# A change to a kernel

A Trainium2 kernel in raw Bass. Each change is traced through the code before it is run; then its result is given, and at the end why.

## The inputs

From the reference program:

~~~python
kernel_name = 'mk_hybrid_d1_jaxref_r8_d96b87'
~~~

The reference program's inputs, by name, type and shape:

~~~text
L0_attn_a_x: float32 [8, 256, 128]
L0_attn_a_Wq: float32 [128, 128]
L0_attn_a_gq: float32 [128]
L0_attn_a_bq: float32 [128]
L0_attn_a_mq: float32 [128]
L0_attn_a_vq: float32 [128]
L0_attn_a_Wk: float32 [128, 128]
L0_attn_a_gk: float32 [128]
L0_attn_a_bk: float32 [128]
L0_attn_a_mk: float32 [128]
L0_attn_a_vk: float32 [128]
L0_attn_a_Wv: float32 [128, 128]
L0_attn_a_gv: float32 [128]
L0_attn_a_bv: float32 [128]
L0_attn_a_mv: float32 [128]
L0_attn_a_vv: float32 [128]
L0_attn_a_Wo: float32 [128, 128]
L0_attn_a_bo: float32 [128]
L0_attn_b_Wq: float32 [16, 128, 64]
L0_attn_b_Wk: float32 [16, 128, 64]
L0_attn_b_Wv: float32 [16, 128, 64]
L0_attn_b_Wo: float32 [16, 64, 128]
L0_attn_b_bq: float32 [16, 64]
L0_attn_b_bk: float32 [16, 64]
L0_attn_b_bv: float32 [16, 64]
L0_attn_b_bo: float32 [128]
L0_ffn_w_gate: int32 [384, 128]
L0_ffn_w_up: int32 [384, 128]
L0_ffn_w_down: int32 [128, 384]
~~~

## The kernel

This version passes the check below.

~~~python
from contextlib import ExitStack
import concourse.bass as bass
from concourse import mybir
P = 128
ALU = mybir.AluOpType
ACT = mybir.ActivationFunctionType
F32 = mybir.dt.float32
F32R = mybir.dt.float32r
I32 = mybir.dt.int32
B, N, D = 8, 256, 128
H, A = 16, 64
F = 384
T = N // P
FC = F // P
U = H // 2
LAST = B * U
LAG = 2
SC = N + P
HALF = 512
HALVES = (slice(0, A), slice(A, P))
EPS = 1e-5
W_SCALE = 1.0 / 127.0
SCORE_SCALE = A ** -0.5
A_STDP, W_OFF, INV_TAU = 0.9, 0.9, 2.0
BIG = 1e30
HEADS = {
    "PE": {"qk": -1.278, "scores": 0.0, "transposes": 2.693, "sum": 3.069},
    "ACT": {"exp1": 0.39, "exp0": 0.465, "pt0": 2.199, "z": 2.767},
    "DVE": {"qk": -1.106, "mask": 0.271, "inverse": 1.471, "pt1": 2.768},
    "POOL": {"norm": 3.377},
}
JOBS = {
    "PE": {"lntA": -13.279, "qkv1": -11.912, "qkv0": -11.79, "qkv2": -11.621, "mean": -11.189, "vwo": -10.379, "aout": -8.824,
           "lntF": -7.173, "gF2": -6.912, "gF0": -6.231, "gF1": -5.901, "dnF": -4.868, "lntB": -2.081, "v1": -0.598, "v0": 2.174,
           "v2": 2.54, "v3": 5.174, "out1": 11.339, "out0": 11.606, "lntP": 15.151, "gP0": 15.974, "gP1": 17.023, "gP2": 19.248,
           "dnP": 22.701},
    "ACT": {"lntA": -13.676, "qkv1": -12.132, "qkv0": -12.082, "qkv2": -11.911, "dist": -11.122, "vwo": -9.804, "lntF": -7.757,
            "gF2": -7.358, "gF1": -6.484, "gF0": -5.949, "lntB": -2.593, "v1": -1.024, "v0": 1.872, "v2": 2.838, "v3": 5.325,
            "lntP": 14.668, "gP0": 15.543, "gP1": 17.278, "gP2": 19.168},
    "DVE": {"lnsA": -17.445, "lntA": -13.062, "mean": -11.026, "sign": -10.221, "aout": -8.363, "lnsF": -8.221, "lntF": -6.887,
            "gF2": -5.959, "gF1": -5.688, "gF0": -5.336, "dnF": -4.681, "lnsB": -4.289, "lntB": -1.706, "out1": 11.28, "out0": 11.876,
            "lnsP": 12.736, "lntP": 15.51, "gP0": 16.543, "gP1": 18.175, "gP2": 19.143, "dnP": 22.856},
    "POOL": {"lnsA": -13.523, "sv": -10.311, "stdp": -8.267, "lnsF": -6.527, "lnsB": -2.301, "bo": 8.947, "lnsP": 16.052},
}
ONCE = {
    "PE": {"bo": -7.196},
    "ACT": {"w0": -19.802, "w1": -17.798, "w3": -14.741, "w5": -10.773, "w2": -5.195, "w4": -4.286},
    "DVE": {"bv": -12.471, "bo": -6.68},
    "POOL": {"w0": -22.399, "w1": -12.777, "w2": -2.943, "w3": -1.872, "w4": 0.687, "w5": 2.435},
}
BANK = {"qk": 0, "lntA": 3, "qkv0": 0, "qkv1": 1, "qkv2": 3, "mean": 2, "vwo": 1, "aout": 2, "lntF": 2, "gF0": 2, "gF1": 3, "gF2": 1,
        "dnF": 2, "lntB": 2, "v0": 0, "v1": 1, "v2": 1, "v3": 3, "bo": 3, "out0": 1, "out1": 3, "lntP": 3, "gP0": 2, "gP1": 3, "gP2": 0,
        "dnP": 3}
EARLY = ("lnsA", "lntA", "qkv0", "qkv1", "qkv2", "sv", "mean", "dist", "sign", "stdp", "vwo", "aout", "lnsF", "lntF", "gF0", "gF1", "gF2", "dnF")
START = [0, 7.97, 16.07, 24.07, 32.01, 40.05, 48.03, 56.07]
def order(engine):
    steps = []
    for name, at in HEADS[engine].items():
        steps += [((m | 1 if name == "sum" else m) + at, name, m) for m in range(LAST)]
    for name, at in JOBS[engine].items():
        steps += [((START[b] if name in EARLY else U * b) + at, name, b) for b in range(B)]
    for name, at in ONCE[engine].items():
        steps.append((at, name, 0))
    return [(name, n) for _, name, n in sorted(steps)]
def bank_turns():
    turns, count = {}, [0] * 4
    for name, n in order("PE"):
        if name in BANK:
            count[BANK[name]] += 1
            turns[name, n] = count[BANK[name]]
    return turns
def build(nc, x_d, wa_d, ga_d, woa_d, boa_d, wqkv_d, wo_d, bqk_d, bv_d, bo_d, wg_d, wu_d, wd_d, out_d):
    x_view = x_d.rearrange("(t p) d -> p t d", p=P)
    out_view = out_d.rearrange("(t p) d -> p t d", p=P)
    turns = bank_turns()
    with ExitStack() as ctx:
        def sb(name, shape, dt=F32):
            return ctx.enter_context(nc.sbuf_tensor(name, shape, dt))
        def sem(name):
            return ctx.enter_context(nc.semaphore(name))
        wa = sb("wa", [P, 3, D])
        wa_hi, wa_lo = sb("wa_hi", [P, 3, D], F32R), sb("wa_lo", [P, 3, D], F32R)
        ga = sb("ga", [P, 4, 3])
        ga_scale, ga_bias, ga_rs, ga_tmp = sb("ga_scale", [P, 3]), sb("ga_bias", [P, 3]), sb("ga_rs", [P, 3]), sb("ga_tmp", [P, 3])
        woa, boa = sb("woa", [P, D]), sb("boa", [P, D])
        wqkv = sb("wqkv", [P, 3, H * A])
        wqkv_hi, wqkv_lo = sb("wqkv_hi", [P, 3, H * A], F32R), sb("wqkv_lo", [P, 3, H * A], F32R)
        wo, bqk, bv = sb("wo", [P, U, D]), sb("bqk", [P, U, 2]), sb("bv", [P, U])
        bo, bv_all, bo_all = sb("bo", [P, D]), sb("bv_all", [P, U, P]), sb("bo_all", [P, D])
        wg_i, wu_i, wd_i = sb("wg_i", [P, F], I32), sb("wu_i", [P, F], I32), sb("wd_i", [P, FC, D], I32)
        wg, wu, wd = sb("wg", [P, F], F32R), sb("wu", [P, F], F32R), sb("wd", [P, FC, D])
        ident = sb("ident", [P, P])
        mask = sb("mask", [P, N])
        mean_w = sb("mean_w", [P, P])
        minus_half = sb("minus_half", [P, T])
        warm = sb("warm", [P, 1])
        x = sb("x", [P, B * T, D])
        stats, mv, rstd, xn = ({k: sb(f"{n}_{k}", [P, T, w]) for k in "AFBP"} for n, w in (("stats", 6), ("mv", 2), ("rstd", 1), ("xn", D)))
        var = {k: sb(f"var_{k}", [P, T]) for k in "AFBP"}
        xt_hi, xt_lo = ({k: sb(f"{n}_{k}", [P, N], F32R) for k in "AFP"} for n in ("xt_hi", "xt_lo"))
        rt_hi, rt_lo = sb("rt_hi", [P, 2, N], F32R), sb("rt_lo", [P, 2, N], F32R)
        t_qkv = sb("t_qkv", [P, 3, N])
        sv, tq, ntk, vwo = sb("sv", [P, N]), sb("tq", [P, N]), sb("ntk", [P, T]), sb("vwo", [P, T, D])
        dist, expd, less, signed, stdp = (sb(n, [P, T, N]) for n in ("dist", "expd", "less", "signed", "stdp"))
        xb = sb("xb", [P, T, D])
        gate_t, gated, hid = ({k: sb(f"{n}_{k}", [P, FC, N]) for k in "FP"} for n in ("gate_t", "gated", "hid"))
        qk = sb("qk", [P, 3, 2, N])
        v = sb("v", [P, 2, T, H * A])
        neg_s = sb("neg_s", [P, 2, 2, SC])
        neg_max, row_sum, row_inv = sb("neg_max", [P, 4, 4]), sb("row_sum", [P, 4, 4]), sb("row_inv", [P, 4, 4])
        prob = sb("prob", [P, 3, 2, SC])
        prob_t = sb("prob_t", [P, 4, 2, SC])
        zt = sb("zt", [P, 2, U, N])
        bank = [ctx.enter_context(nc.psum_tensor(f"bank{i}", [P, 512], F32)) for i in range(8)]
        ring, z_ps, G = bank[0:3], bank[3], bank[4:8]
        ld_x = [sem(f"ld_x{b}") for b in range(B)]
        ld_o, ld_a, ld_f, ld_w, ld_b = (sem(n) for n in ("ld_o", "ld_a", "ld_f", "ld_w", "ld_b"))
        consts = sem("consts")
        consts_in = sem("consts_in")
        wa_ready, ga_v, ga_pow, ga_ready, wf_ready = sem("wa_ready"), sem("ga_v"), sem("ga_pow"), sem("ga_ready"), sem("wf_ready")
        w_hi, w_lo, bv_s = [sem(f"w_hi{i}") for i in range(6)], [sem(f"w_lo{i}") for i in range(6)], sem("bv_s")
        link_s, pool_link = sem("link"), sem("pool_link")
        var_s, rstd_s, xn_s = ({k: sem(f"{n}_{k}") for k in "AFBP"} for n in ("var_s", "rstd_s", "xn_s"))
        hi_s = {k: sem(f"hi_s_{k}") for k in "AFBP"}
        g_full, g_free = [sem(f"g_full{i}") for i in range(4)], [sem(f"g_free{i}") for i in range(4)]
        sv_s, less_s, dist_s, exp_s, sign_s, stdp_s, xb_s, xbo_s = (sem(n) for n in
            ("sv_s", "less_s", "dist_s", "exp_s", "sign_s", "stdp_s", "xb_s", "xbo_s"))
        gate_s = {k: [sem(f"gate_s_{k}{c}") for c in range(FC)] for k in "FP"}
        s_full, s_masked, p_inv, p_norm = sem("s_full"), sem("s_masked"), sem("p_inv"), sem("p_norm")
        p_exp = [sem("p_exp0"), sem("p_exp1")]
        pt_full, pt_sb_a, pt_sb_b, pv_done, z_sb = (sem(n) for n in ("pt_full", "pt_sb_a", "pt_sb_b", "pv_done", "z_sb"))
        stored = sem("stored")
        def full(eng, job, n):
            eng.wait_ge(g_full[BANK[job]], turns[job, n])
        def freed(eng, job, n):
            eng.wait_ge(g_free[BANK[job]], turns[job, n])
        def home(job):
            return G[BANK[job]], g_full[BANK[job]], g_free[BANK[job]]
        def s_bank(m, e):
            return ring[(4 * m + e) % 3]
        def t_bank(m, e):
            return ring[(4 * (m + LAG) + 2 + e) % 3]
        def queries(m, h):
            return prob_t[:, m % 4, :, :].rearrange("p e (j s) -> p (e j) s", s=P)[:, :, HALVES[h]]
        block = ctx.enter_context(nc.Block())
        @block.sync
        def _(sp):
            sp.dma_start(x[:, 0:T, :], x_view[:, 0:T, :]).then_inc(ld_x[0], 16)
            for dst, src in ((ga, ga_d), (wa, wa_d)):
                sp.dma_start(dst[:], src).then_inc(ld_a, 16)
            for dst, src in ((woa, woa_d), (boa, boa_d)):
                sp.dma_start(dst[:], src).then_inc(ld_o, 16)
            for dst, src in ((wg_i, wg_d), (wu_i, wu_d), (wd_i, wd_d)):
                sp.dma_start(dst[:], src).then_inc(ld_f, 16)
            for b in range(1, B):
                sp.dma_start(x[:, b * T:(b + 1) * T, :], x_view[:, b * T:(b + 1) * T, :]).then_inc(ld_x[b], 16)
            for dst, src in ((bqk, bqk_d), (wo, wo_d), (bv, bv_d), (bo, bo_d)):
                sp.dma_start(dst[:], src).then_inc(ld_b, 16)
            for b in range(B):
                freed(sp, "dnP", b)
                sp.dma_start(out_view[:, b * T:(b + 1) * T, :], x[:, b * T:(b + 1) * T, :]).then_inc(stored, 16)
            sp.wait_ge(stored, 16 * B)
        @block.tensor
        def _(pe):
            def split3(out, w_hi_ap, w_lo_ap, r_hi_ap, r_lo_ap):
                nc.tensor.matmul(out, w_hi_ap, r_hi_ap, start=True, stop=False)
                nc.tensor.matmul(out, w_lo_ap, r_hi_ap, start=False, stop=False)
                return nc.tensor.matmul(out, w_hi_ap, r_lo_ap, start=False, stop=True)
            def take(job, n):
                if turns[job, n] > 1:
                    pe.wait_ge(g_free[BANK[job]], turns[job, n] - 1)
            def side(job, b):
                out, done, _ = home(job)
                if job.startswith("lnt"):
                    k = job[3]
                    if job == "lntA" and b == 0:
                        pe.wait_ge(consts, 1)
                    pe.wait_ge(xn_s[k], b + 1)
                    take(job, b)
                    for j in range(T):
                        last = nc.tensor.transpose(out[:, j * P:(j + 1) * P], xn[k][:, j, :], ident[:])
                    last.then_inc(done, 1)
                elif job.startswith("qkv"):
                    w = int(job[3])
                    if b == 0:
                        pe.wait_ge(wa_ready, 1)
                    freed(pe, "lntA", b)
                    take(job, b)
                    split3(out[:, 0:N], wa_hi[:, w, :], wa_lo[:, w, :], xt_hi["A"][:], xt_lo["A"][:]).then_inc(done, 1)
                elif job == "mean":
                    freed(pe, "qkv0", b)
                    freed(pe, "qkv1", b)
                    take(job, b)
                    nc.tensor.matmul(out[:, 0:N], mean_w[:], t_qkv[:, 0, :], start=True, stop=True)
                    for j in range(T):
                        last = nc.tensor.matmul(out[:, N + j:N + j + 1], t_qkv[:, 1, j * P:(j + 1) * P], mean_w[:, 0:1], start=True, stop=True)
                    last.then_inc(done, 1)
                elif job == "vwo":
                    if b == 0:
                        pe.wait_ge(ld_o, 32)
                    pe.wait_ge(sv_s, b + 1)
                    take(job, b)
                    for j in range(T):
                        last = nc.tensor.matmul(out[:, j * D:(j + 1) * D], sv[:, j * P:(j + 1) * P], woa[:], start=True, stop=True)
                    last.then_inc(done, 1)
                elif job == "aout":
                    freed(pe, "vwo", b)
                    pe.wait_ge(stdp_s, b + 1)
                    take(job, b)
                    for q in range(T):
                        for k in range(T):
                            last = nc.tensor.matmul(out[:, q * D:(q + 1) * D], stdp[:, k, q * P:(q + 1) * P], vwo[:, k, :],
                                                    start=(k == 0), stop=(k == T - 1))
                    last.then_inc(done, 1)
                elif job[0] == "g":
                    k, c = job[1], int(job[2])
                    if b == 0:
                        pe.wait_ge(wf_ready, 1)
                    freed(pe, f"lnt{k}", b)
                    cs = slice(c * P, (c + 1) * P)
                    take(job, b)
                    for w, cols in ((wg, slice(0, N)), (wu, slice(N, 2 * N))):
                        nc.tensor.matmul(out[:, cols], w[:, cs], xt_hi[k][:], start=True, stop=False)
                        last = nc.tensor.matmul(out[:, cols], w[:, cs], xt_lo[k][:], start=False, stop=True)
                    last.then_inc(done, 1)
                elif job in ("dnF", "dnP"):
                    k = job[2]
                    for c in range(FC):
                        freed(pe, f"g{k}{c}", b)
                    take(job, b)
                    for j in range(T):
                        for c in range(FC):
                            last = nc.tensor.matmul(out[:, j * D:(j + 1) * D], hid[k][:, c, j * P:(j + 1) * P], wd[:, c, :],
                                                    start=(c == 0), stop=(c == FC - 1))
                    last.then_inc(done, 1)
                elif job == "bo":
                    pe.wait_ge(bv_s, 1)
                    take(job, b)
                    for u in range(U):
                        last = nc.tensor.matmul(out[:, 0:D], bv_all[:, u, :], wo[:, u, :], start=(u == 0), stop=(u == U - 1))
                    last.then_inc(done, 1)
                elif job in ("out0", "out1"):
                    j = int(job[3])
                    pe.wait_ge(z_sb, U // 2 * (b + 1))
                    take(job, b)
                    for u in range(U):
                        last = nc.tensor.matmul(out[:, 0:D], zt[:, b % 2, u, j * P:(j + 1) * P], wo[:, u, :], start=(u == 0), stop=(u == U - 1))
                    last.then_inc(done, 1)
                elif job[0] == "v":
                    g, j = divmod(int(job[1]), T)
                    freed(pe, "lntB", b)
                    if b == 0:
                        pe.wait_ge(w_lo[4 + g], 1)
                    take(job, b)
                    hs = slice(g * HALF, (g + 1) * HALF)
                    js = slice(j * P, (j + 1) * P)
                    split3(out[:], rt_hi[:, b % 2, js], rt_lo[:, b % 2, js], wqkv_hi[:, 2, hs], wqkv_lo[:, 2, hs]).then_inc(done, 1)
            def projections(m):
                b, u = divmod(m, U)
                W, done, _ = home("qk")
                if u == 0:
                    freed(pe, "lntB", b)
                if m in (0, U // 2):
                    pe.wait_ge(w_lo[m // (U // 2)], 1)
                    pe.wait_ge(w_lo[2 + m // (U // 2)], 1)
                take("qk", m)
                us = slice(u * P, (u + 1) * P)
                for w in range(2):
                    last = split3(W[:, w * N:(w + 1) * N], wqkv_hi[:, w, us], wqkv_lo[:, w, us], rt_hi[:, b % 2, :], rt_lo[:, b % 2, :])
                last.then_inc(done, 1)
            def scores(m):
                freed(pe, "qk", m)
                if m:
                    pe.wait_ge(s_masked, 2 * m)
                if m > LAG:
                    pe.wait_ge(pt_sb_a, m - LAG)
                r = m % 3
                for e, half in enumerate(HALVES):
                    nc.tensor.matmul(s_bank(m, e)[:, 0:P], qk[half, r, 0, 0:P], qk[half, r, 1, 0:P], start=True, stop=True)
                for e, half in enumerate(HALVES):
                    nc.tensor.matmul(s_bank(m, e)[:, P:SC], qk[half, r, 0, P:N], qk[half, r, 1, :], start=True, stop=True).then_inc(s_full, 1)
            def transposes(m):
                pe.wait_ge(p_norm, 2 * m + 2)
                if m:
                    pe.wait_ge(pt_sb_b, m)
                if m + LAG < LAST:
                    pe.wait_ge(s_masked, 2 * (m + LAG) + 1)
                for e in range(2):
                    for j in range(3):
                        for h, half in enumerate(HALVES):
                            at = (3 * e + j) * A
                            last = nc.tensor.transpose(t_bank(m, h)[:, at:at + A], prob[half, m % 3, e, j * P:(j + 1) * P], ident[half, half])
                            if e == 1 and j == 2:
                                last.then_inc(pt_full, 1)
            def weighted_sum(m):
                b, u = divmod(m, U)
                pe.wait_ge(pt_sb_a, m + 1)
                pe.wait_ge(pt_sb_b, m + 1)
                if u == 0:
                    freed(pe, "v0", b)
                    freed(pe, "v1", b)
                if u == U // 2:
                    freed(pe, "v2", b)
                    freed(pe, "v3", b)
                if m % 2 == 0 and m:
                    pe.wait_ge(z_sb, m // 2)
                t = m % 2 * N
                for k, cols in ((0, slice(0, N)), (1, slice(N, SC))):
                    for e, half in enumerate(HALVES):
                        h = 2 * u + e
                        last = nc.tensor.matmul(z_ps[half, t + k * P:t + N], v[:, b % 2, k, h * A:(h + 1) * A], prob_t[:, m % 4, e, cols],
                                                start=(k == 0), stop=(k == 1), skip_group_check=True)
                last.then_inc(pv_done, 1)
            steps = {"scores": scores, "transposes": transposes, "qk": projections, "sum": weighted_sum}
            for name, n in order("PE"):
                if name in steps:
                    steps[name](n)
                else:
                    side(name, n)
        @block.scalar
        def _(act):
            for w in range(3):
                act.dma_start(wqkv[:, w, :], wqkv_d[:, w, :]).then_inc(ld_w, 16)
            act.wait_ge(consts_in, 4)
            nc.scalar.activation(warm[:], minus_half[:, 0:1], ACT.Tanh)
            def side(job, b):
                if job.startswith("lnt"):
                    k = job[3]
                    full(act, job, b)
                    src = home(job)[0]
                    if k == "A" and b:
                        for w in range(3):
                            full(act, f"qkv{w}", b - 1)
                    if k in "FP" and b:
                        for c in range(FC):
                            full(act, f"g{k}{c}", b - 1)
                    if k == "B" and b >= 2:
                        for c in range(2 * T):
                            full(act, f"v{c}", b - 2)
                        full(act, "qk", U * (b - 1) - 1)
                    dst = rt_hi[:, b % 2, :] if k == "B" else xt_hi[k][:]
                    nc.scalar.activation(dst, src[:, 0:N], ACT.Copy).then_inc(hi_s[k], 1)
                elif job.startswith("qkv"):
                    w = int(job[3])
                    src, _, free = home(job)
                    if b == 0:
                        act.wait_ge(ga_ready, 1)
                    full(act, job, b)
                    if w < 2 and b:
                        full(act, "mean", b - 1)
                    if w == 2 and b:
                        act.wait_ge(sv_s, b)
                    nc.scalar.activation(t_qkv[:, w, :], src[:, 0:N], ACT.Tanh, bias=ga_bias[:, w:w + 1], scale=ga_scale[:, w:w + 1]).then_inc(free, 1)
                elif job == "vwo":
                    src, _, free = home(job)
                    full(act, job, b)
                    if b:
                        full(act, "aout", b - 1)
                    nc.scalar.activation(vwo[:], src[:, 0:N].rearrange("p (j d) -> p j d", d=D), ACT.Copy).then_inc(free, 1)
                elif job[0] == "g":
                    k, c = job[1], int(job[2])
                    full(act, job, b)
                    if b:
                        freed(act, f"g{k}{c}", b - 1)
                    nc.scalar.activation(gate_t[k][:, c, :], home(job)[0][:, 0:N], ACT.Tanh, scale=0.5 * W_SCALE).then_inc(gate_s[k][c], 1)
                elif job in ("v0", "v1", "v2", "v3"):
                    g, j = divmod(int(job[1]), T)
                    src, _, free = home(job)
                    full(act, job, b)
                    if b >= 2:
                        act.wait_ge(pv_done, U * (b - 1))
                    nc.scalar.activation(v[:, b % 2, j, g * HALF:(g + 1) * HALF], src[:], ACT.Copy).then_inc(free, 1)
                elif job[0] == "w" and job != "vwo":
                    i = int(job[1])
                    act.wait_ge(ld_w, 48)
                    ws = slice(i % 2 * HALF, (i % 2 + 1) * HALF)
                    nc.scalar.activation(wqkv_hi[:, i // 2, ws], wqkv[:, i // 2, ws], ACT.Copy).then_inc(w_hi[i], 1)
                elif job == "dist":
                    freed(act, "mean", b)
                    if b:
                        act.wait_ge(sign_s, b)
                    for j in range(T):
                        last = nc.scalar.activation(dist[:, j, :], tq[:], ACT.Abs, bias=ntk[:, j:j + 1])
                    last.then_inc(dist_s, 1)
                    act.wait_ge(dist_s, b + 1)
                    nc.scalar.activation(expd[:], dist[:], ACT.Exp, scale=-INV_TAU).then_inc(exp_s, 1)
            def exp(m, e):
                r, q = m % 3, m % 4
                act.wait_ge(s_masked, 2 * m + e + 1)
                if m >= 3:
                    act.wait_ge(pt_full, 2 * (m - 2))
                if m >= 4:
                    act.wait_ge(p_inv, m - 3)
                nc.scalar.activation(prob[:, r, e, 0:P], neg_s[:, m % 2, e, 0:P], ACT.Exp, bias=neg_max[:, q, 2 * e:2 * e + 1], scale=-1.0,
                                     accum_out=row_sum[:, q, 2 * e:2 * e + 1])
                nc.scalar.activation(prob[:, r, e, P:SC], neg_s[:, m % 2, e, P:SC], ACT.Exp, bias=neg_max[:, q, 2 * e + 1:2 * e + 2], scale=-1.0,
                                     accum_out=row_sum[:, q, 2 * e + 1:2 * e + 2]).then_inc(p_exp[e], 1)
            def pt_evac(m):
                act.wait_ge(pt_full, 2 * m + 1)
                if m >= 4:
                    act.wait_ge(pv_done, m - 3)
                nc.scalar.activation(queries(m, 0), t_bank(m, 0)[:, 0:SC].rearrange("p (k s) -> p k s", s=A), ACT.Copy).then_inc(pt_sb_a, 1)
            def z_evac(m):
                b, u = divmod(m, U)
                act.wait_ge(pv_done, m + 1)
                if b >= 2:
                    full(act, "out0", b - 2)
                    full(act, "out1", b - 2)
                nc.scalar.activation(zt[:, b % 2, u - 1:u + 1, :], z_ps[:].rearrange("p (u s) -> p u s", s=N), ACT.Copy).then_inc(z_sb, 1)
            for name, n in order("ACT"):
                if name in ("exp0", "exp1"):
                    exp(n, int(name[3]))
                elif name == "pt0":
                    pt_evac(n)
                elif name == "z":
                    if n % 2:
                        z_evac(n)
                else:
                    side(name, n)
        @block.vector
        def _(dve):
            links = [0]
            def link(ins):
                ins.then_inc(link_s, 1)
                links[0] += 1
                dve.wait_ge(link_s, links[0])
            def side(job, b):
                ts = slice(b * T, (b + 1) * T)
                if job.startswith("lns"):
                    k = job[3]
                    if k == "A":
                        dve.wait_ge(ld_x[b], 16)
                    elif k == "P":
                        freed(dve, "out0", b)
                        freed(dve, "out1", b)
                    else:
                        freed(dve, {"F": "aout", "B": "dnF"}[k], b)
                    for j in range(T):
                        last = nc.vector.bn_stats(stats[k][:, j, :], x[:, b * T + j, :])
                    link(last)
                    if b:
                        dve.wait_ge(xn_s[k], b)
                    for j in range(T):
                        last = nc.vector.bn_aggr(mv[k][:, j, :], stats[k][:, j, :])
                    link(last)
                    nc.vector.tensor_scalar(var[k][:], mv[k][:, :, 1], EPS, None, ALU.add).then_inc(var_s[k], 1)
                    if k == "A" and b == 0:
                        dve.wait_ge(ld_a, 32)
                        link(nc.vector.tensor_copy(wa_hi[:], wa[:]))
                        nc.vector.tensor_tensor(wa_lo[:], wa[:], wa_hi[:].bitcast(F32), ALU.subtract).then_inc(wa_ready, 1)
                        nc.vector.tensor_scalar(ga_tmp[:], ga[:, 3, :], EPS, None, ALU.add).then_inc(ga_v, 1)
                        dve.wait_ge(ga_pow, 1)
                        link(nc.vector.scalar_tensor_tensor(ga_scale[:], ga_rs[:], 2.0, ga[:, 0, :], ALU.mult, ALU.mult))
                        link(nc.vector.tensor_tensor(ga_tmp[:], ga[:, 2, :], ga_scale[:], ALU.mult))
                        link(nc.vector.scalar_tensor_tensor(ga_bias[:], ga[:, 1, :], 2.0, ga_tmp[:], ALU.mult, ALU.subtract))
                        nc.vector.tensor_scalar(ga_bias[:], ga_bias[:], -2.0, None, ALU.add).then_inc(ga_ready, 1)
                elif job == "mean":
                    src, _, free = home(job)
                    full(dve, job, b)
                    if b:
                        dve.wait_ge(exp_s, b)
                    nc.vector.tensor_scalar(tq[:], src[:, 0:N], 0.5, None, ALU.add)
                    nc.vector.tensor_scalar(ntk[:], src[:, N:N + T], 0.5, -1.0, ALU.add, ALU.mult).then_inc(free, 1)
                    freed(dve, job, b)
                    for j in range(T):
                        last = nc.vector.tensor_scalar(less[:, j, :], tq[:], ntk[:, j:j + 1], 0.0, ALU.add, ALU.is_lt)
                    last.then_inc(less_s, 1)
                    if b == 0:
                        dve.wait_ge(ld_f, 48)
                        nc.vector.tensor_copy(wg[:], wg_i[:])
                        nc.vector.tensor_copy(wu[:], wu_i[:])
                        nc.vector.tensor_copy(wd[:], wd_i[:]).then_inc(wf_ready, 1)
                elif job == "aout":
                    src, _, free = home(job)
                    full(dve, job, b)
                    dve.wait_ge(xb_s, b + 1)
                    nc.vector.tensor_tensor(x[:, ts, :], src[:, 0:N].rearrange("p (j d) -> p j d", d=D), xb[:], ALU.add).then_inc(free, 1)
                elif job in ("dnF", "dnP"):
                    src, _, free = home(job)
                    full(dve, job, b)
                    nc.vector.scalar_tensor_tensor(x[:, ts, :], src[:, 0:N].rearrange("p (j d) -> p j d", d=D), 0.5 * W_SCALE ** 3, x[:, ts, :],
                                                   ALU.mult, ALU.add).then_inc(free, 1)
                elif job in ("out0", "out1"):
                    j = b * T + int(job[3])
                    src, _, free = home(job)
                    full(dve, job, b)
                    dve.wait_ge(xbo_s, b + 1)
                    nc.vector.tensor_tensor(x[:, j, :], src[:, 0:D], x[:, j, :], ALU.add).then_inc(free, 1)
                elif job == "bv":
                    dve.wait_ge(ld_b, 64)
                    nc.vector.tensor_copy(bv_all[:], bv[:].unsqueeze(2).to_broadcast([P, U, P])).then_inc(bv_s, 1)
                elif job == "bo":
                    src, _, free = home(job)
                    full(dve, job, b)
                    nc.vector.tensor_tensor(bo_all[:], src[:, 0:D], bo[:], ALU.add).then_inc(free, 1)
                elif job.startswith("lnt"):
                    k = job[3]
                    src, _, free = home(job)
                    dve.wait_ge(hi_s[k], b + 1)
                    hi, lo = (rt_hi[:, b % 2, :], rt_lo[:, b % 2, :]) if k == "B" else (xt_hi[k][:], xt_lo[k][:])
                    nc.vector.tensor_tensor(lo, src[:, 0:N], hi.bitcast(F32), ALU.subtract).then_inc(free, 1)
                elif job[0] == "g":
                    k, c = job[1], int(job[2])
                    src, _, free = home(job)
                    dve.wait_ge(gate_s[k][c], b + 1)
                    link(nc.vector.scalar_tensor_tensor(gated[k][:, c, :], gate_t[k][:, c, :], 1.0, src[:, 0:N], ALU.add, ALU.mult))
                    if b:
                        full(dve, f"dn{k}", b - 1)
                    nc.vector.tensor_tensor(hid[k][:, c, :], gated[k][:, c, :], src[:, N:2 * N], ALU.mult).then_inc(free, 1)
                elif job == "sign":
                    dve.wait_ge(less_s, b + 1)
                    dve.wait_ge(exp_s, b + 1)
                    if b:
                        dve.wait_ge(stdp_s, b)
                    nc.vector.scalar_tensor_tensor(signed[:], less[:], -0.5, expd[:], ALU.add, ALU.mult).then_inc(sign_s, 1)
            def mask_max(m):
                q = m % 4
                for e in range(2):
                    S = s_bank(m, e)
                    dve.wait_ge(s_full, 2 * m + e + 1)
                    if m >= 2:
                        dve.wait_ge(p_exp[e], m - 1)
                    nc.vector.tensor_tensor_reduce(out=neg_s[:, m % 2, e, 0:P], in0=S[:, 0:P], in1=mask[:, P:N], scale=-SCORE_SCALE, scalar=3e38,
                                                   op0=ALU.add, op1=ALU.min, accum_out=neg_max[:, q, 2 * e:2 * e + 1])
                    nc.vector.tensor_tensor_reduce(out=neg_s[:, m % 2, e, P:SC], in0=S[:, P:SC], in1=mask[:], scale=-SCORE_SCALE, scalar=3e38,
                                                   op0=ALU.add, op1=ALU.min, accum_out=neg_max[:, q, 2 * e + 1:2 * e + 2]).then_inc(s_masked, 1)
            def pt_evac(m):
                dve.wait_ge(pt_full, 2 * m + 2)
                if m >= 4:
                    dve.wait_ge(pv_done, m - 3)
                nc.vector.tensor_copy(queries(m, 1), t_bank(m, 1)[:, 0:SC].rearrange("p (k s) -> p k s", s=A)).then_inc(pt_sb_b, 1)
            def inverse(m):
                dve.wait_ge(p_exp[0], m + 1)
                dve.wait_ge(p_exp[1], m + 1)
                if m >= 4:
                    dve.wait_ge(p_norm, 2 * (m - 3))
                nc.vector.reciprocal(row_inv[:, m % 4, :], row_sum[:, m % 4, :]).then_inc(p_inv, 1)
            def projected(m):
                u = m % U
                if m == 0:
                    dve.wait_ge(ld_b, 64)
                W, _, free = home("qk")
                full(dve, "qk", m)
                if m >= 3:
                    dve.wait_ge(s_full, 2 * (m - 2))
                nc.vector.tensor_tensor(qk[:, m % 3, :, :], W[:].rearrange("p (w s) -> p w s", s=N),
                                        bqk[:, u, :].unsqueeze(2).to_broadcast([P, 2, N]), ALU.add).then_inc(free, 1)
            steps = {"mask": mask_max, "inverse": inverse, "pt1": pt_evac, "qk": projected}
            for name, n in order("DVE"):
                if name == "mask" and n == 0:
                    dve.wait_ge(consts, 2)
                if name in steps:
                    steps[name](n)
                else:
                    side(name, n)
        @block.gpsimd
        def _(pool):
            nc.gpsimd.memset(ident[:], 0.0).then_inc(consts_in, 1)
            nc.gpsimd.memset(mask[:], 0.0).then_inc(consts_in, 1)
            nc.gpsimd.memset(mean_w[:], -0.5 / D).then_inc(consts_in, 1)
            nc.gpsimd.memset(minus_half[:], -0.5).then_inc(consts_in, 1)
            pool.wait_ge(consts_in, 4)
            nc.gpsimd.affine_select(out=ident[:], in_=ident[:], compare_op=ALU.not_equal, fill=1.0, base=0,
                                    pattern=[[-1, P]], channel_multiplier=1).then_inc(consts, 1)
            nc.gpsimd.affine_select(out=mask[:, P:N], in_=mask[:, P:N], compare_op=ALU.is_ge, fill=-BIG, base=0,
                                    pattern=[[-1, P]], channel_multiplier=1).then_inc(consts, 1)
            def side(job, b):
                ts = slice(b * T, (b + 1) * T)
                if job.startswith("lns"):
                    k = job[3]
                    pool.wait_ge(var_s[k], b + 1)
                    nc.gpsimd.tensor_tensor(rstd[k][:, :, 0], var[k][:], minus_half[:], ALU.pow).then_inc(rstd_s[k], 1)
                    pool.wait_ge(rstd_s[k], b + 1)
                    if b:
                        full(pool, f"lnt{k}", b - 1)
                    for j in range(T):
                        last = nc.gpsimd.tensor_scalar(xn[k][:, j, :], x[:, b * T + j, :], mv[k][:, j, 0:1], rstd[k][:, j, :], ALU.subtract, ALU.mult)
                    last.then_inc(xn_s[k], 1)
                    if k == "A" and b == 0:
                        pool.wait_ge(ga_v, 1)
                        nc.gpsimd.tensor_tensor(ga_rs[:], ga_tmp[:], minus_half[:, 0:1].to_broadcast([P, 3]), ALU.pow).then_inc(ga_pow, 1)
                    if k == "A":
                        if b == 0:
                            pool.wait_ge(ld_o, 32)
                        if b:
                            freed(pool, "aout", b - 1)
                        nc.gpsimd.tensor_tensor(xb[:], x[:, ts, :], boa[:].unsqueeze(1).to_broadcast([P, T, D]), ALU.add).then_inc(xb_s, 1)
                elif job == "bo":
                    if b == 0:
                        freed(pool, "bo", 0)
                    pool.wait_ge(xn_s["B"], b + 1)
                    nc.gpsimd.tensor_tensor(x[:, ts, :], x[:, ts, :], bo_all[:].unsqueeze(1).to_broadcast([P, T, D]), ALU.add).then_inc(xbo_s, 1)
                elif job == "sv":
                    freed(pool, "qkv2", b)
                    if b:
                        full(pool, "vwo", b - 1)
                    nc.gpsimd.tensor_scalar(sv[:], t_qkv[:, 2, :], 0.5, 0.5, ALU.mult, ALU.add).then_inc(sv_s, 1)
                elif job[0] == "w":
                    i = int(job[1])
                    pool.wait_ge(w_hi[i], 1)
                    ws = slice(i % 2 * HALF, (i % 2 + 1) * HALF)
                    nc.gpsimd.tensor_tensor(wqkv_lo[:, i // 2, ws], wqkv[:, i // 2, ws], wqkv_hi[:, i // 2, ws].bitcast(F32), ALU.subtract).then_inc(w_lo[i], 1)
                elif job == "stdp":
                    pool.wait_ge(sign_s, b + 1)
                    if b:
                        full(pool, "aout", b - 1)
                    nc.gpsimd.tensor_scalar(stdp[:], signed[:], 2.0 * A_STDP, W_OFF, ALU.mult, ALU.add).then_inc(stdp_s, 1)
            def normalise(m):
                pool.wait_ge(p_inv, m + 1)
                for j, cols in ((0, slice(0, P)), (1, slice(P, SC))):
                    pr = prob[:, m % 3, :, cols]
                    inv = row_inv[:, m % 4, j::2].unsqueeze(2).to_broadcast([P, 2, cols.stop - cols.start])
                    nc.gpsimd.tensor_tensor(pr, pr, inv, ALU.mult).then_inc(p_norm, 1)
            for name, n in order("POOL"):
                if name == "norm":
                    normalise(n)
                else:
                    side(name, n)
def kernel(**inputs):
    import numpy as np
    import concourse.bacc as bacc
    from concourse.bass_utils import run_bass_kernel_spmd
    a = {k.removeprefix("L0_"): np.asarray(v) for k, v in inputs.items()}
    x = a["attn_a_x"]
    def head_pairs(w):
        return w.reshape(H // 2, P, D).transpose(1, 0, 2)
    arrays = {
        "x": x.reshape(B * N, D),
        "wa": np.stack([a[f"attn_a_W{c}"] for c in "qkv"], 1),
        "ga": np.stack([np.stack([a[f"attn_a_{n}{c}"] for c in "qkv"], 1) for n in "gbmv"], 1),
        "woa": a["attn_a_Wo"],
        "boa": np.tile(a["attn_a_bo"][None, :], (P, 1)),
        "wqkv": np.stack([a[f"attn_b_W{c}"].transpose(1, 0, 2).reshape(D, H * A) for c in "qkv"], 1),
        "wo": head_pairs(a["attn_b_Wo"]),
        "bqk": np.stack([a[f"attn_b_b{c}"].reshape(H // 2, P).T for c in "qk"], 2),
        "bv": a["attn_b_bv"].reshape(H // 2, P).T,
        "bo": np.tile(a["attn_b_bo"][None, :], (P, 1)),
        "wg": a["ffn_w_gate"].T,
        "wu": a["ffn_w_up"].T,
        "wd": a["ffn_w_down"].T.reshape(FC, P, D).transpose(1, 0, 2),
    }
    arrays = {f"{k}_in": np.ascontiguousarray(v) for k, v in arrays.items()}
    nc = bacc.Bacc("TRN2", target_bir_lowering=False, num_devices=1)
    args = [nc.dram_tensor(k, v.shape, mybir.dt.from_np(v.dtype), kind="ExternalInput").ap() for k, v in arrays.items()]
    out = nc.dram_tensor("out", (B * N, D), F32, kind="ExternalOutput").ap()
    build(nc, *args, out)
    r = run_bass_kernel_spmd(nc, [arrays], core_ids=[0])
    return r.results[0]["out"].reshape(x.shape)
~~~

## The check

Each version is built for the chip and then run in the instruction-level simulator with its race detector on. The run must end, and the outputs must be finite and agree with the reference within bounds. A version can fail by a data race, a semaphore race, a deadlock, NaN or inf, wrong values, a read of memory that it has not written, or a refusal by the build. The simulator fills memory that was never written with NaN and refuses most reads of bytes that still belong to an earlier tile.

## Change 1, to the kernel above

~~~diff
--- before.py
+++ after.py
@@ -14,7 +14,6 @@
 FC = F // P
 U = H // 2
 LAST = B * U
-LAG = 2
 SC = N + P
 HALF = 512
 HALVES = (slice(0, A), slice(A, P))
@@ -24,39 +23,36 @@
 A_STDP, W_OFF, INV_TAU = 0.9, 0.9, 2.0
 BIG = 1e30
 HEADS = {
-    "PE": {"qk": -1.278, "scores": 0.0, "transposes": 2.693, "sum": 3.069},
-    "ACT": {"exp1": 0.39, "exp0": 0.465, "pt0": 2.199, "z": 2.767},
-    "DVE": {"qk": -1.106, "mask": 0.271, "inverse": 1.471, "pt1": 2.768},
-    "POOL": {"norm": 3.377},
+    "PE": {"scores": 0.0, "transposes": 2.4, "qk": -1.5, "sum": 2.9},
+    "ACT": {"exp0": 0.1, "exp1": 0.5, "pt0": 2.4, "z": 2.95},
+    "DVE": {"mask": 0.1, "inverse": 1.0, "pt1": 2.4, "qk": -1.45},
+    "POOL": {"norm": 1.1},
 }
 JOBS = {
-    "PE": {"lntA": -13.279, "qkv1": -11.912, "qkv0": -11.79, "qkv2": -11.621, "mean": -11.189, "vwo": -10.379, "aout": -8.824,
-           "lntF": -7.173, "gF2": -6.912, "gF0": -6.231, "gF1": -5.901, "dnF": -4.868, "lntB": -2.081, "v1": -0.598, "v0": 2.174,
-           "v2": 2.54, "v3": 5.174, "out1": 11.339, "out0": 11.606, "lntP": 15.151, "gP0": 15.974, "gP1": 17.023, "gP2": 19.248,
-           "dnP": 22.701},
-    "ACT": {"lntA": -13.676, "qkv1": -12.132, "qkv0": -12.082, "qkv2": -11.911, "dist": -11.122, "vwo": -9.804, "lntF": -7.757,
-            "gF2": -7.358, "gF1": -6.484, "gF0": -5.949, "lntB": -2.593, "v1": -1.024, "v0": 1.872, "v2": 2.838, "v3": 5.325,
-            "lntP": 14.668, "gP0": 15.543, "gP1": 17.278, "gP2": 19.168},
-    "DVE": {"lnsA": -17.445, "lntA": -13.062, "mean": -11.026, "sign": -10.221, "aout": -8.363, "lnsF": -8.221, "lntF": -6.887,
-            "gF2": -5.959, "gF1": -5.688, "gF0": -5.336, "dnF": -4.681, "lnsB": -4.289, "lntB": -1.706, "out1": 11.28, "out0": 11.876,
-            "lnsP": 12.736, "lntP": 15.51, "gP0": 16.543, "gP1": 18.175, "gP2": 19.143, "dnP": 22.856},
-    "POOL": {"lnsA": -13.523, "sv": -10.311, "stdp": -8.267, "lnsF": -6.527, "lnsB": -2.301, "bo": 8.947, "lnsP": 16.052},
+    "PE": {"lntA": -11.8, "qkv0": -10.8, "qkv1": -10.4, "qkv2": -9.8, "mean": -9.4, "vwo": -8.4, "aout": -7.4, "lntF": -6.4, "gF0": -5.8,
+           "gF1": -5.4, "gF2": -4.8, "dnF": -4.4, "lntB": -3.4, "v0": -0.4, "v1": 0.2, "v2": 1.2, "v3": 3.2, "out0": 10.2, "out1": 11.2,
+           "lntP": 12.2, "gP0": 13.2, "gP1": 13.6, "gP2": 14.2, "dnP": 15.6},
+    "ACT": {"lntA": -11.7, "qkv0": -10.7, "qkv1": -10.3, "qkv2": -9.7, "dist": -8.7, "vwo": -8.3, "lntF": -6.3, "gF0": -5.7, "gF1": -5.3,
+            "gF2": -4.7, "lntB": -3.3, "v0": -0.3, "v1": 0.3, "v2": 1.3, "v3": 3.3, "lntP": 12.3, "gP0": 13.3, "gP1": 13.7, "gP2": 14.3},
+    "DVE": {"lnsA": -12.8, "lntA": -11.3, "mean": -9.3, "sign": -8.3, "aout": -7.3, "lnsF": -7.25, "lntF": -6.0, "gF0": -5.3, "gF1": -4.8,
+            "gF2": -4.3, "dnF": -4.0, "lnsB": -3.95, "lntB": -2.9, "out0": 10.3, "out1": 11.3, "lnsP": 11.35, "lntP": 12.6, "gP0": 13.6,
+            "gP1": 14.1, "gP2": 14.6, "dnP": 15.8},
+    "POOL": {"lnsA": -12.4, "sv": -9.2, "stdp": -7.9, "lnsF": -6.9, "lnsB": -3.5, "bo": -2.5, "lnsP": 11.6},
 }
 ONCE = {
-    "PE": {"bo": -7.196},
-    "ACT": {"w0": -19.802, "w1": -17.798, "w3": -14.741, "w5": -10.773, "w2": -5.195, "w4": -4.286},
-    "DVE": {"bv": -12.471, "bo": -6.68},
-    "POOL": {"w0": -22.399, "w1": -12.777, "w2": -2.943, "w3": -1.872, "w4": 0.687, "w5": 2.435},
+    "PE": {"bo": -2.6},
+    "ACT": {"w0": -11.0, "w2": -10.5, "w4": -9.0, "w1": -8.5, "w3": -7.5, "w5": -6.5},
+    "DVE": {"bv": -10.0, "bo": -2.4},
+    "POOL": {"w0": -10.9, "w2": -10.4, "w4": -8.9, "w1": -8.4, "w3": -7.4, "w5": -6.4},
 }
-BANK = {"qk": 0, "lntA": 3, "qkv0": 0, "qkv1": 1, "qkv2": 3, "mean": 2, "vwo": 1, "aout": 2, "lntF": 2, "gF0": 2, "gF1": 3, "gF2": 1,
-        "dnF": 2, "lntB": 2, "v0": 0, "v1": 1, "v2": 1, "v3": 3, "bo": 3, "out0": 1, "out1": 3, "lntP": 3, "gP0": 2, "gP1": 3, "gP2": 0,
-        "dnP": 3}
+BANK = {"qk": 0, "sum": 2, "lntA": 1, "qkv0": 2, "qkv1": 0, "qkv2": 1, "mean": 2, "vwo": 0, "aout": 2, "lntF": 1, "gF0": 2, "gF1": 0, "gF2": 1, "dnF": 2,
+        "lntB": 1, "v0": 0, "v1": 1, "v2": 2, "v3": 0, "bo": 0, "out0": 2, "out1": 0, "lntP": 1, "gP0": 2, "gP1": 0, "gP2": 1, "dnP": 2}
 EARLY = ("lnsA", "lntA", "qkv0", "qkv1", "qkv2", "sv", "mean", "dist", "sign", "stdp", "vwo", "aout", "lnsF", "lntF", "gF0", "gF1", "gF2", "dnF")
-START = [0, 7.97, 16.07, 24.07, 32.01, 40.05, 48.03, 56.07]
+START = [0, 8, 16, 24, 32, 40, 48, 56]
 def order(engine):
     steps = []
     for name, at in HEADS[engine].items():
-        steps += [((m | 1 if name == "sum" else m) + at, name, m) for m in range(LAST)]
+        steps += [(m + at, name, m) for m in range(LAST) if name != "sum" or m % 2]
     for name, at in JOBS[engine].items():
         steps += [((START[b] if name in EARLY else U * b) + at, name, b) for b in range(B)]
     for name, at in ONCE[engine].items():
@@ -112,7 +108,7 @@
         prob_t = sb("prob_t", [P, 4, 2, SC])
         zt = sb("zt", [P, 2, U, N])
         bank = [ctx.enter_context(nc.psum_tensor(f"bank{i}", [P, 512], F32)) for i in range(8)]
-        ring, z_ps, G = bank[0:3], bank[3], bank[4:8]
+        s_banks, t_banks, G = bank[0:2], bank[2:4], bank[4:8]
         ld_x = [sem(f"ld_x{b}") for b in range(B)]
         ld_o, ld_a, ld_f, ld_w, ld_b = (sem(n) for n in ("ld_o", "ld_a", "ld_f", "ld_w", "ld_b"))
         consts = sem("consts")
@@ -128,7 +124,7 @@
         gate_s = {k: [sem(f"gate_s_{k}{c}") for c in range(FC)] for k in "FP"}
         s_full, s_masked, p_inv, p_norm = sem("s_full"), sem("s_masked"), sem("p_inv"), sem("p_norm")
         p_exp = [sem("p_exp0"), sem("p_exp1")]
-        pt_full, pt_sb_a, pt_sb_b, pv_done, z_sb = (sem(n) for n in ("pt_full", "pt_sb_a", "pt_sb_b", "pv_done", "z_sb"))
+        pt_full, pt_sb_a, pt_sb_b = (sem(n) for n in ("pt_full", "pt_sb_a", "pt_sb_b"))
         stored = sem("stored")
         def full(eng, job, n):
             eng.wait_ge(g_full[BANK[job]], turns[job, n])
@@ -136,10 +132,6 @@
             eng.wait_ge(g_free[BANK[job]], turns[job, n])
         def home(job):
             return G[BANK[job]], g_full[BANK[job]], g_free[BANK[job]]
-        def s_bank(m, e):
-            return ring[(4 * m + e) % 3]
-        def t_bank(m, e):
-            return ring[(4 * (m + LAG) + 2 + e) % 3]
         def queries(m, h):
             return prob_t[:, m % 4, :, :].rearrange("p e (j s) -> p (e j) s", s=P)[:, :, HALVES[h]]
         block = ctx.enter_context(nc.Block())
@@ -241,7 +233,7 @@
                     last.then_inc(done, 1)
                 elif job in ("out0", "out1"):
                     j = int(job[3])
-                    pe.wait_ge(z_sb, U // 2 * (b + 1))
+                    freed(pe, "sum", U * (b + 1) - 1)
                     take(job, b)
                     for u in range(U):
                         last = nc.tensor.matmul(out[:, 0:D], zt[:, b % 2, u, j * P:(j + 1) * P], wo[:, u, :], start=(u == 0), stop=(u == U - 1))
@@ -272,46 +264,44 @@
                 freed(pe, "qk", m)
                 if m:
                     pe.wait_ge(s_masked, 2 * m)
-                if m > LAG:
-                    pe.wait_ge(pt_sb_a, m - LAG)
                 r = m % 3
                 for e, half in enumerate(HALVES):
-                    nc.tensor.matmul(s_bank(m, e)[:, 0:P], qk[half, r, 0, 0:P], qk[half, r, 1, 0:P], start=True, stop=True)
+                    nc.tensor.matmul(s_banks[e][:, 0:P], qk[half, r, 0, 0:P], qk[half, r, 1, 0:P], start=True, stop=True)
                 for e, half in enumerate(HALVES):
-                    nc.tensor.matmul(s_bank(m, e)[:, P:SC], qk[half, r, 0, P:N], qk[half, r, 1, :], start=True, stop=True).then_inc(s_full, 1)
+                    nc.tensor.matmul(s_banks[e][:, P:SC], qk[half, r, 0, P:N], qk[half, r, 1, :], start=True, stop=True).then_inc(s_full, 1)
             def transposes(m):
                 pe.wait_ge(p_norm, 2 * m + 2)
                 if m:
+                    pe.wait_ge(pt_sb_a, m)
                     pe.wait_ge(pt_sb_b, m)
-                if m + LAG < LAST:
-                    pe.wait_ge(s_masked, 2 * (m + LAG) + 1)
                 for e in range(2):
                     for j in range(3):
                         for h, half in enumerate(HALVES):
                             at = (3 * e + j) * A
-                            last = nc.tensor.transpose(t_bank(m, h)[:, at:at + A], prob[half, m % 3, e, j * P:(j + 1) * P], ident[half, half])
+                            last = nc.tensor.transpose(t_banks[h][:, at:at + A], prob[half, m % 3, e, j * P:(j + 1) * P], ident[half, half])
                             if e == 1 and j == 2:
                                 last.then_inc(pt_full, 1)
-            def weighted_sum(m):
+            def weighted_sums(m):
                 b, u = divmod(m, U)
+                out, done, _ = home("sum")
                 pe.wait_ge(pt_sb_a, m + 1)
                 pe.wait_ge(pt_sb_b, m + 1)
-                if u == 0:
+                if u == 1:
                     freed(pe, "v0", b)
                     freed(pe, "v1", b)
-                if u == U // 2:
+                if u == U // 2 + 1:
                     freed(pe, "v2", b)
                     freed(pe, "v3", b)
-                if m % 2 == 0 and m:
-                    pe.wait_ge(z_sb, m // 2)
-                t = m % 2 * N
-                for k, cols in ((0, slice(0, N)), (1, slice(N, SC))):
-                    for e, half in enumerate(HALVES):
-                        h = 2 * u + e
-                        last = nc.tensor.matmul(z_ps[half, t + k * P:t + N], v[:, b % 2, k, h * A:(h + 1) * A], prob_t[:, m % 4, e, cols],
-                                                start=(k == 0), stop=(k == 1), skip_group_check=True)
-                last.then_inc(pv_done, 1)
-            steps = {"scores": scores, "transposes": transposes, "qk": projections, "sum": weighted_sum}
+                take("sum", m)
+                for i in (m - 1, m):
+                    t = i % 2 * N
+                    for k, cols in ((0, slice(0, N)), (1, slice(N, SC))):
+                        for e, half in enumerate(HALVES):
+                            h = 2 * (i % U) + e
+                            last = nc.tensor.matmul(out[half, t + k * P:t + N], v[:, b % 2, k, h * A:(h + 1) * A], prob_t[:, i % 4, e, cols],
+                                                    start=(k == 0), stop=(k == 1), skip_group_check=True)
+                last.then_inc(done, 1)
+            steps = {"scores": scores, "transposes": transposes, "qk": projections, "sum": weighted_sums}
             for name, n in order("PE"):
                 if name in steps:
                     steps[name](n)
@@ -368,7 +358,7 @@
                     src, _, free = home(job)
                     full(act, job, b)
                     if b >= 2:
-                        act.wait_ge(pv_done, U * (b - 1))
+                        full(act, "sum", U * (b - 1) - 1)
                     nc.scalar.activation(v[:, b % 2, j, g * HALF:(g + 1) * HALF], src[:], ACT.Copy).then_inc(free, 1)
                 elif job[0] == "w" and job != "vwo":
                     i = int(job[1])
@@ -398,23 +388,23 @@
             def pt_evac(m):
                 act.wait_ge(pt_full, 2 * m + 1)
                 if m >= 4:
-                    act.wait_ge(pv_done, m - 3)
-                nc.scalar.activation(queries(m, 0), t_bank(m, 0)[:, 0:SC].rearrange("p (k s) -> p k s", s=A), ACT.Copy).then_inc(pt_sb_a, 1)
+                    full(act, "sum", m - 4 | 1)
+                nc.scalar.activation(queries(m, 0), t_banks[0][:, 0:SC].rearrange("p (k s) -> p k s", s=A), ACT.Copy).then_inc(pt_sb_a, 1)
             def z_evac(m):
                 b, u = divmod(m, U)
-                act.wait_ge(pv_done, m + 1)
+                src, _, free = home("sum")
+                full(act, "sum", m)
                 if b >= 2:
                     full(act, "out0", b - 2)
                     full(act, "out1", b - 2)
-                nc.scalar.activation(zt[:, b % 2, u - 1:u + 1, :], z_ps[:].rearrange("p (u s) -> p u s", s=N), ACT.Copy).then_inc(z_sb, 1)
+                nc.scalar.activation(zt[:, b % 2, u - 1:u + 1, :], src[:].rearrange("p (u s) -> p u s", s=N), ACT.Copy).then_inc(free, 1)
             for name, n in order("ACT"):
                 if name in ("exp0", "exp1"):
                     exp(n, int(name[3]))
                 elif name == "pt0":
                     pt_evac(n)
-                elif name == "z":
-                    if n % 2:
-                        z_evac(n)
+                elif name == "sum":
+                    z_evac(n)
                 else:
                     side(name, n)
         @block.vector
@@ -516,7 +506,7 @@
             def mask_max(m):
                 q = m % 4
                 for e in range(2):
-                    S = s_bank(m, e)
+                    S = s_banks[e]
                     dve.wait_ge(s_full, 2 * m + e + 1)
                     if m >= 2:
                         dve.wait_ge(p_exp[e], m - 1)
@@ -527,8 +517,8 @@
             def pt_evac(m):
                 dve.wait_ge(pt_full, 2 * m + 2)
                 if m >= 4:
-                    dve.wait_ge(pv_done, m - 3)
-                nc.vector.tensor_copy(queries(m, 1), t_bank(m, 1)[:, 0:SC].rearrange("p (k s) -> p k s", s=A)).then_inc(pt_sb_b, 1)
+                    full(dve, "sum", m - 4 | 1)
+                nc.vector.tensor_copy(queries(m, 1), t_banks[1][:, 0:SC].rearrange("p (k s) -> p k s", s=A)).then_inc(pt_sb_b, 1)
             def inverse(m):
                 dve.wait_ge(p_exp[0], m + 1)
                 dve.wait_ge(p_exp[1], m + 1)
~~~

### Trace

1. The diff in order.
- `LAG` is removed.
- `HEADS` gets new times. PE keeps `"sum"`, and ACT keeps `"z": 2.95`.
- `JOBS`, `ONCE` and `START` get new times, which move the program order of PE, ACT, DVE and POOL.
- `BANK` is remapped over G[0..3] (bank4..7). It adds `"sum": 2` and moves every other job among g_full/g_free 0..3.
- `order` now keeps `"sum"` only for odd m, at its own time.
- PSUM: `s_banks` = bank0,1, `t_banks` = bank2,3, and `z_ps` is gone.
- Semaphores `pv_done` and `z_sb` are gone; g_full[2] and g_free[2] take their place.
- `out0`/`out1` wait on `freed(pe, "sum", U*(b+1)-1)`.
- `scores` loses the `pt_sb_a` wait. `transposes` loses the `s_masked` wait and gains a `pt_sb_a` wait.
- `weighted_sums` handles the pair m-1, m into G[2], with `take` and `done`.
- ACT: the waits of `v*`, `pt_evac` and `z_evac` are renamed, and the dispatch becomes `elif name == "sum": z_evac(n)`.
- DVE: `s_banks` in `mask_max`, and `t_banks` plus a new wait in `pt_evac`.

2. Score banks. Can `scores(1)` overwrite bank0 before it is read? It waits `s_masked >= 2*m` = 2, and both halves of mask(0) increment `s_masked` after their last read of the bank. The transposes no longer use bank0 or bank1, so the removed `pt_sb_a` wait guarded nothing that remains. The same holds at m=63, with value 126.

3. Transpose banks. `transposes(1)` waits `pt_sb_a >= 1` and `pt_sb_b >= 1`, so both readers of m=0 are done. The old `s_masked` wait protected ring banks that were shared with scores, and no bank is shared now. The transposes from partitions 0..63 go to bank2 and those from 64..127 to bank3, so different row tiles stay in different banks. The Trainium skill, under PSUM, describes two row tiles writing one bank as a collision, which this avoids.

4. `prob_t` reuse. `pt_evac(4)` waits `full("sum", 4-4|1)`. Python evaluates `m - 4 | 1` as `(m-4)|1`, giving 1. `weighted_sums(1)` reads slots 0 and 1, so its completion covers slot 0. For m=5 the value is again 1, and for m=6 it is 3. These indices are all odd, so the `turns` keys exist.

5. The sum itself. For m=1, i runs over 0 and 1, t = 0 and 256, h = 0..3, and the output is G[2][half, ...]. K is the full 128 partitions and the two halves are column tiles. Per region, k=0 starts over N columns and k=1 accumulates into columns P..N. As i=1 starts, its start clears bits of the bank, but i=0 is already complete. With e inside k, the starts for e=0 and e=1 lie on different quadrants. That accumulation is sound.

6. Bank 2 turns on PE, by time: qkv0(0) -10.8 → 1, mean(0) -9.4 → 2, aout(0) -7.4 → 3, gF0(0) -5.8 → 4, dnF(0) -4.4 → 5, qkv0(1) -2.8 → 6, mean(1) -1.4 → 7, aout(1) 0.6 → 8, v2(0) 1.2 → 9, gF0(1) 2.2 → 10, dnF(1) 3.6 → 11, sum(1) 3.9 → 12, qkv0(2) 5.2 → 13, sum(3) 5.9 → 14. Each turn needs one g_free[2] increment from its evacuator.

7. Who frees turn 12? Only `z_evac` does, through `.then_inc(free, 1)` on `home("sum")`. Its caller is ACT's loop: `elif name == "sum": z_evac(n)`. The names in that loop come from `order("ACT")`, which reads `HEADS["ACT"]` = exp0, exp1, pt0, z. There is no `"sum"` key there, nor in `JOBS["ACT"]` or `ONCE["ACT"]`.

8. What happens to name `"z"`? It is neither exp, `"pt0"` nor `"sum"`, so it goes to `side("z", n)`, now for every m. In that function `"z"` does not start with lnt or qkv, is not vwo, its first letter is neither g nor w, and it is neither v0..v3 nor dist. No branch matches and there is no else that raises. So no instruction is emitted and the build does not stop there. `zt` is never written and turn 12 is never freed.

9. Consequence. `take("qkv0", 2)` waits `g_free[2] >= 12`. The increments available are turns 1..11, that is 11. Later bank 2 evacuators cannot add one, because each waits, itself or through ACT's gate activation, for g_full[2] at 13 or more, which PE would have to raise after this wait. PE is in order and stands there for ever. ACT then stands at its `full("qkv0", 2)`, DVE and POOL run out of inputs behind them, and SP waits for dnP(0), which PE never reaches.

10. Does something else fail first? Could reading unwritten `zt` come before the stop? `out0(0)` sits at 10.2, after the stuck 5.2, and would itself wait on freed sum(7). It is never reached.

11. Order before 3.9. Ties: PE vwo(1) at 8-8.4 against v0(0) at -0.4, and ACT 8-8.3 against -0.3, all on bank 0. In doubles both 8-8.4 and 8-8.3 come out slightly below the literal, so vwo goes first on both engines and they agree. The turn before them is qk(0) at -1.5, freed by DVE at -1.45, while qk(1) at -0.5 is freed at -0.45. lntA(1) on PE at -3.8 is freed by DVE at -3.3, ahead of DVE's lntB(0) at -2.9, so lntB(0) on bank 1 gets through. bo at -2.6 is freed at -2.4, before qkv1(1) needs the DVE for anything later. No earlier cycle appears, and one would be the same kind of failure.

12. Races before the stop. Every G bank write goes through `take`, and its readers wait on full or on the hi/gate semaphores as before. g_free increments from ACT and DVE are serialised by `take`. Pool's early bo(0) at -2.5 follows `xn_s["B"]` and freed bo, so x is no longer being read by that batch's norm. `neg_s` and `prob` keep their waits, and exp0 before exp1 uses separate `p_exp` semaphores. These close.

13. Weighing. The missing `z_evac` is certain on every schedule and met at PE's qkv0(2), before any output leaves. Forecast: all engines come to rest on waits, with g_free[2] one short.

Verdict before the run: it deadlocks (chance of passing: 2 in 100).

### Result

The version deadlocked.

~~~text
DeadlockException: Deadlock detected!
simulate(): machine quiescent with 14 timeline(s) still parked — deadlock:
  Core 0: PE waits for ACT, ACT waits for PE.
  Core 0: PE is stuck at I-424 (Matmult, kernel.py:158): g_free2 (Sem157) is 11 and must be >= 12. ACT I-3597 (Activation, kernel.py:343) would add 1, but comes 1 instruction after I-3596, where ACT is stuck; 60 more instructions would add to it.
  Core 0: ACT is stuck at I-3596 (EventSemaphore, just before kernel.py:343): g_full2 (Sem153) is 12 and must be >= 13. PE I-426 (Matmult, kernel.py:160) would add 1, but comes 2 instructions after I-424, where PE is stuck; 91 more instructions would add to it.
  Core 0: SP is stuck at I-72 (DMACopy, kernel.py:153): g_free2 (Sem157) is 11 and must be >= 28. DVE I-5073 (TensorScalarPtr, kernel.py:453) would add 1, but comes 21 instructions after I-5048, where DVE is stuck; 60 more instructions would ad
~~~

## Trying a fix

Steps 7 to 9 found it: PE's g_free2, 11 of 12, lacks sum(1)'s free; ACT's g_full2, 12 of 13, awaits qkv0(2). ACT's key must be "sum". Tied times would deadlock next: vwo(2) behind v0(1), out0(0) behind gF0(2), qkv0(3) behind gP0(0); `BANK` must part them.

~~~diff
--- before.py
+++ after.py
@@ -25,5 +25,5 @@
 HEADS = {
     "PE": {"scores": 0.0, "transposes": 2.4, "qk": -1.5, "sum": 2.9},
-    "ACT": {"exp0": 0.1, "exp1": 0.5, "pt0": 2.4, "z": 2.95},
+    "ACT": {"exp0": 0.1, "exp1": 0.5, "pt0": 2.4, "sum": 2.95},
     "DVE": {"mask": 0.1, "inverse": 1.0, "pt1": 2.4, "qk": -1.45},
     "POOL": {"norm": 1.1},
@@ -47,5 +47,5 @@
 }
 BANK = {"qk": 0, "sum": 2, "lntA": 1, "qkv0": 2, "qkv1": 0, "qkv2": 1, "mean": 2, "vwo": 0, "aout": 2, "lntF": 1, "gF0": 2, "gF1": 0, "gF2": 1, "dnF": 2,
-        "lntB": 1, "v0": 0, "v1": 1, "v2": 2, "v3": 0, "bo": 0, "out0": 2, "out1": 0, "lntP": 1, "gP0": 2, "gP1": 0, "gP2": 1, "dnP": 2}
+        "lntB": 1, "v0": 2, "v1": 1, "v2": 2, "v3": 0, "bo": 0, "out0": 3, "out1": 3, "lntP": 3, "gP0": 3, "gP1": 3, "gP2": 3, "dnP": 3}
 EARLY = ("lnsA", "lntA", "qkv0", "qkv1", "qkv2", "sv", "mean", "dist", "sign", "stdp", "vwo", "aout", "lnsF", "lntF", "gF0", "gF1", "gF2", "dnF")
 START = [0, 8, 16, 24, 32, 40, 48, 56]
~~~

With key "sum", `order` gives ACT the odd m only and `z_evac` frees each turn. The unused G[3] takes the jobs from out0 to dnP, and v0 fits bank 2 between mean and sum. Some PE steps still wait for a later-timed DVE step, as sum(1) for dnF(1) at 4.0, but DVE gets there without later PE work. A missed tie on another bank is the main risk. Chance of passing: 86 in 100.

The patched version passed the check.

The run confirms both hunks together; neither ran alone, so the ties named in the cause rest on arithmetic, and the patched version was not run on a chip. That `BANK` "must" part the ties is too strong, since other times in the tables could part them too. The key cures the missing free by emitting `z_evac` again. The jobs from out0 to dnP now share G[3], which gives up their rotation over three banks: gP1, for one, must wait until DVE frees gP0. The pair sums and dedicated score and transpose banks stay.

## Why change 1 failed

The rule comes from the code: a wait cannot pass if its one missing increment was never emitted and the rest stand behind it. Before the change `elif name == "z":` matched its key. A chip would hang too. The ties have a second rule, also from the code and not run alone: `sorted` settles equal times by name, and the step that frees a turn must be reached without PE work at or after the step that waits for it. For qkv0(3), DVE's gP0(0) at 13.6 stands behind pt1(11) at 13.4, which needs PE's transposes(11), after qkv0(3).

The trace in hindsight. Steps 7 and 8 decided it, with step 6 giving the turn. One side remark in step 11 is false: "The turn before them is qk(0) at -1.5". On bank 0 the turn just before vwo(1) is qk(1), at 1 - 1.5 = -0.5. Step 1 is wrong that the new `BANK` "moves every other job": qk, v0, v1, mean, aout, gF0, gF2, dnF and gP0 keep their index; nor does it use "G[0..3]", since no job has bank 3. The verdict rests on neither. Step 11 stopped at 3.9, so its tie between vwo(1) and v0(0) says nothing of later batches, where rounding differs. The patched version keeps the score, transpose and `prob_t` waits and the pair sum of steps 2 to 5, and it passed.

To carry over. When step names in a schedule table drive string dispatch and a change renames a step, match every engine's keys against that engine's dispatch, especially where the fallback silently emits nothing, and confirm that each bank turn still has an instruction that frees it. Then check each bank's turns in every batch, equal and nearly equal times above all: the step that frees a turn must be reached without later work of the engine that waits for it.
